# A change to a kernel

A Trainium2 kernel in raw Bass. Each change is traced through the code before it is run; then its result is given, and at the end why.

## The inputs

From the reference program:

~~~python
kernel_name = 'mk_seq_preln_d1_jaxref_r8_1b1e2f'
_drawn_inputs = setup_inputs
def setup_inputs(seed: int=0):
    np.random.seed(seed)
    _w = jnp.asarray
    def _L0_attn_setup():
        import jax, jax.numpy as jnp
        import numpy as np
        B, T, D = (2, 256, 128)
        H = 16
        HD = D // H
        key = jax.random.key(seed)
        ks = jax.random.split(key, 6)
        s = D ** (-0.5)
        x = jax.random.normal(ks[0], (B, T, D), dtype=jnp.float32)
        Wq = jax.random.normal(ks[1], (D, D), dtype=jnp.float32) * s
        Wk = jax.random.normal(ks[2], (D, D), dtype=jnp.float32) * s
        Wv = jax.random.normal(ks[3], (D, D), dtype=jnp.float32) * s
        Wo = jax.random.normal(ks[4], (D, D), dtype=jnp.float32) * s
        bo = jnp.zeros((D,), dtype=jnp.float32)
        return {'x': x, 'Wq': Wq, 'Wk': Wk, 'Wv': Wv, 'Wo': Wo, 'bo': bo}
    _L0_attn_in = _L0_attn_setup()
    def _L0_ffn_setup():
        import jax, jax.numpy as jnp
        import numpy as np
        TEMPERATURE = 1.0
        TOPK = 2
        key = jax.random.key(seed)
        ks = jax.random.split(key, 6)
        S, B, H, F, E = (256, 4, 128, 512, 8)
        x = jax.random.normal(ks[0], (S, B, H), dtype=jnp.float32)
        gate_w = jax.random.normal(ks[1], (E, H), dtype=jnp.float32) * (1.0 / np.sqrt(H))
        w1 = jax.random.normal(ks[2], (E, H, F), dtype=jnp.float32) * (1.0 / np.sqrt(H))
        b1 = jnp.zeros((E, F), dtype=jnp.float32)
        w2 = jax.random.normal(ks[3], (E, F, H), dtype=jnp.float32) * (1.0 / np.sqrt(F))
        b2 = jnp.zeros((E, H), dtype=jnp.float32)
        return {'x': x, 'gate_w': gate_w, 'w1': w1, 'b1': b1, 'w2': w2, 'b2': b2}
    _L0_ffn_in = _L0_ffn_setup()
    _d = {'L0_attn_x': _L0_attn_in['x'], 'L0_attn_Wq': _L0_attn_in['Wq'], 'L0_attn_Wk': _L0_attn_in['Wk'], 'L0_attn_Wv': _L0_attn_in['Wv'], 'L0_attn_Wo': _L0_attn_in['Wo'], 'L0_attn_bo': _L0_attn_in['bo'], 'L0_ffn_gate_w': _L0_ffn_in['gate_w'], 'L0_ffn_w1': _L0_ffn_in['w1'], 'L0_ffn_b1': _L0_ffn_in['b1'], 'L0_ffn_w2': _L0_ffn_in['w2'], 'L0_ffn_b2': _L0_ffn_in['b2']}
    _x0 = _d['L0_attn_x']
    _d['L0_attn_x'] = jax.random.normal(jax.random.fold_in(jax.random.key(seed), 1), (8, 512, 128), dtype=_x0.dtype)
    del _x0
    return _d
def setup_inputs(seed=0):
    import zlib
    import numpy as np
    out = dict(_drawn_inputs(seed))
    spreads = {'L0_attn_bo': (0.0, 0.1), 'L0_ffn_b1': (0.0, 0.274), 'L0_ffn_b2': (0.0, 0.1)}
    factors = {}
    for name, (base, spread) in spreads.items():
        noise = np.random.default_rng([zlib.crc32(name.encode()), seed]).standard_normal(out[name].shape)
        drawn = base * np.exp(spread * noise) if base else spread * noise
        out[name] = jnp.asarray(drawn.astype(out[name].dtype))
    for name, factor in factors.items():
        out[name] = (out[name] * factor).astype(out[name].dtype)
    return out
~~~

## The kernel

This version passes the check below. Parts that the changes do not touch are left out, as marked.

~~~python
from contextlib import ExitStack
import concourse.bass as bass
from concourse import mybir
F32 = mybir.dt.float32
BF16 = mybir.dt.bfloat16
U32 = mybir.dt.uint32
I32 = mybir.dt.int32
ALU = mybir.AluOpType
ACT = mybir.ActivationFunctionType
AX_X = mybir.AxisListType.X
P = 128
BATCH, T, D = 8, 512, 128
HEADS = 16
HD = D // HEADS
CH = T // P
TILES = BATCH * CH
GROUPS = 4
# ... lines 18 to 28 stand in the diff
NEG = -3.0e38
E, F, TOPK = 8, 512, 2
FC = F // P
KNOWN = 5
SORTED = (KNOWN, BATCH - 1, BATCH)
LISTS = len(SORTED)
FULL_BLOCKS = tuple(n * T // P for n in SORTED)
CAP = FULL_BLOCKS[-1] + 1
EMPTY = E * CAP
SLOT_ENDS = tuple((n * T * TOPK + E * (P - 1)) // P for n in SORTED)
NSLOTS = SLOT_ENDS[-1]
FIRST_SLOTS = -(-(KNOWN * T * TOPK - E * (P - 1)) // P)
SLOTS = (FIRST_SLOTS, NSLOTS - FIRST_SLOTS)
ROOT_MAGIC = float(0x5F3759DF)
TOKEN, BEST = D, D + 1
# ... lines 44 to 49 left out
ROUNDS = -(-NSLOTS // ROUND)
# ... lines 51 to 55 left out
SCATTERS6 = {slot: 1 + number for number, slot in enumerate(range(1, 14, 2))}
SCATTERS = {slot: number for number, slot in enumerate((15, 17, 18, 20, 21, 23, 24, 25))}
# ... lines 58 to 62 left out
def late_batch(b):
    return int(b >= KNOWN)
def on_ring_of(tasks, bank):
    return len(range(bank, tasks, RING))
def on_ring(n, end):
# ... lines 68 to 75 stand in the diff
NSCORE = len(SCORE_TASKS)
PE_MASKED = 3
PROB_TASKS = (
    [[(0, h, 0)] for h in range(GH)]
    + [[(1, h, 0), (3, h, 3 * P)] for h in range(GH)]
    + [[(2, h, 0), (2, h + 1, 2 * P)] for h in range(0, GH, 2)]
)
NPROB = len(PROB_TASKS)
PT_OF = {(i, h): n * T + c0 for n, task in enumerate(PROB_TASKS) for i, h, c0 in task}
PT_COLS = NPROB * T
NORMALISE = [(0, 9), (1, 2), (1, 4), (1, 6)]
KEY_BLOCKS = (0, 1, 3, 2)
def at_least(eng, sem, n):
    if not isinstance(n, int) or n > 0:
        eng.wait_ge(sem, n)
def score_turn(s, a):
    return (s * NSCORE + a) % RING, (s * NSCORE + a) // RING
def prob_turn(s, n):
    return (s * NPROB + n) % RING, (s * NPROB + n) // RING
AHEAD_QKV = 2
def layer(nc, x, wq, wk, wv, wo, bo, gate_w, w1, b1, w2, b2, out):
    with ExitStack() as ctx:
# ... lines 98 to 101 left out
        def sem(name):
            return ctx.enter_context(nc.semaphore(name))
        def sems(name, n):
            return [sem(f"{name}{i}") for i in range(n)]
# ... lines 106 to 119 left out
        identb = sb("identb", [P, P], BF16)
        mask_row = sb("mask_row", [P, T], BF16)
        mask_qk = mask_row[:, T - P:]
        own = sb("own", [P, GH], BF16)
        zeros = sb("zeros", [P, 1])
        xn = sb("xn", [P, 2, CH, D])
        xnT = sb("xnT", [P, 2, T])
        qrest = sb("qrest", [P, 2, T])
        krest = sb("krest", [P, 2, T])
        pad_row = sb("pad_row", [P, XW])
        qparts = sb("qparts", [P, 2, PARTS, T], BF16)
        kparts = sb("kparts", [P, 2, PARTS, T], BF16)
        v_all = sb("v_all", [P, TILES, D + E])
        Qs = sb("Qs", [P, GROUPS, GH, T], BF16)
        Ks = sb("Ks", [P, GROUPS, GH, T], BF16)
        Vs = sb("Vs", [P, GROUPS, CH, GH, VW])
        PT = sb("PT", [P, PT_COLS])
        maxs = sb("maxs", [P, 2, CH, GH])
        mrest = sb("mrest", [P, 2, CH, GH])
        mparts = sb("mparts", [P, 2, CH, PARTS, GH], BF16)
        shiftT = sb("shiftT", [SHIFTS, 2, T], BF16)
        Os = sb("Os", [P, 2, T])
        rsum = sb("rsum", [P, CH, GH])
# ... lines 143 to 161 left out
        base = cst[:, INT0[1]:INT0[2]]
# ... lines 163 to 201 left out
        y_t = Qs[:, :, :, :].rearrange("p g h t -> p (g h t)").bitcast(F32)[:, 0:Y_RING * D].rearrange("p (n d) -> p n d", n=Y_RING)
# ... lines 203 to 206 left out
        token_y = nc.dram_tensor("token_y", [YROWS, D], F32, kind="Internal").ap()
        q_dram = nc.dram_tensor("q_parts", [BATCH, GROUPS, PARTS, HD * GH, T], BF16, kind="Internal").ap()
        k_dram = nc.dram_tensor("k_parts", [BATCH, PARTS, GROUPS, HD * GH, T], BF16, kind="Internal").ap()
        psS = ps("psS", [P, RING, 512])
        psT = ps("psT", [P, RING, 512])
# ... lines 212 to 214 left out
        late = psS[:, 1, :]
        banks = [psT[:, 0, :], psT[:, 1, :], psT[:, 2, :], psS[:, 2, :]]
        xT_bank, q_bank, k_bank, v_bank = (
            (psO[:, :], psT[:, 2, :]), (psT[:, 0, :], psO[:, :]), (psT[:, 1, :], psS[:, 2, :]), (psM[:, :], psS[:, 1, :]))
        x_in, w_in, wo_in, gate_in = sems("x_in", BATCH), sem("w_in"), sem("wo_in"), sem("gate_in")
        wperm, consts, const_step = sem("wperm"), sem("consts"), sem("const_step")
        slots_set, rows_cleared, zeros_set = sem("slots_set"), sem("rows_cleared"), sem("zeros_set")
        ln = sem("ln")
        var_done, std_done = sem("var_done"), sem("std_done")
        xn_ready, xT_ready, xT_copied = sem("xn_ready"), sem("xT_ready"), sem("xT_copied")
        q_ready, q_first, q_rest, q_second, qsplit_done = (
            sem(n) for n in ("q_ready", "q_first", "q_rest", "q_second", "qsplit_done"))
        k_ready, k_first, k_rest, k_second, ksplit_done = (
            sem(n) for n in ("k_ready", "k_first", "k_rest", "k_second", "ksplit_done"))
        v_ready, v_copied = sem("v_ready"), sem("v_copied")
        q_stored, k_stored = sems("q_stored", 2), sems("k_stored", 2)
        xb_done = sem("xb_done")
        qk_loaded, shift_loaded = sems("qk_loaded", GROUPS), sems("shift_loaded", GROUPS)
        v_loaded = sem("v_loaded")
        scores_ready, scores_used = sems("scores_ready", RING), sems("scores_used", RING)
        shift_step, shift_split = sem("shift_step"), sems("shift_split", 2)
        shiftT_ready, shiftT_copied = sem("shiftT_ready"), sem("shiftT_copied")
        prob_ready, prob_done, masked = sems("prob_ready", RING), sems("prob_done", RING), sem("masked")
        pv_first, pv_done = sem("pv_first"), sem("pv_done")
        heads_copied, headsT_ready, rsum_done, normed = (sem(n) for n in ("heads_copied", "headsT_ready", "rsum_done", "normed"))
        attnT_ready, attnT_copied, o_ready, x2_done = (sem(n) for n in ("attnT_ready", "attnT_copied", "o_ready", "x2_done"))
        out_done, pool_turn, sp_turn = sem("out_done"), sem("pool_turn"), sem("sp_turn")
        moe_in, turned_ready, turned_copied = sem("moe_in"), sem("turned_ready"), sem("turned_copied")
        x_score_step, x_scored, scored, scaled = (sem(n) for n in ("x_score_step", "x_scored", "scored", "scaled"))
        pads_set, xs_cleared, filled = sem("pads_set"), sem("xs_cleared"), sem("filled")
        roots_ready, stats_done, moments_done, guess_step, root_step = (
            sem(n) for n in ("roots_ready", "stats_done", "moments_done", "guess_step", "root_step"))
        best_step, second_step, place_step, full_step = (sem(n) for n in ("best_step", "second_step", "place_step", "full_step"))
        counts_kept, blocks_listed = sem("counts_kept"), sem("blocks_listed")
        iotas, sort_consts, tokens_set = sem("iotas"), sem("sort_consts"), sem("tokens_set")
        xn2_ready, xn2_last, logits_kept = sem("xn2_ready"), sem("xn2_last"), sem("logits_kept")
        picks_done, ranks_ready, ranks_kept, placed, routed, exp_done = (
            sem(n) for n in ("picks_done", "ranks_ready", "ranks_kept", "placed", "routed", "exp_done"))
        scattered, combined, best_added = sems("scattered", 2), sem("combined"), sem("best_added")
        results_loaded, tile_loaded = sems("results_loaded", BATCH - 1), sems("tile_loaded", CH)
        row_found, xs_loaded = sem("row_found"), sems("xs_loaded", ROUND)
# ... lines 256 to 273 stand in the diff
            for c in range(first, first + CH // 2):
                t = TILES - CH + c
                rows = token_y[t * P * TOPK:(t + 1) * P * TOPK, :].rearrange("(p k) d -> p (k d)", k=TOPK)
                eng.dma_start(yg[BATCH - 1][:, c, :, :].rearrange("p k d -> p (k d)"), rows).then_inc(tile_loaded[c], 16)
        def expert_reader(eng):
            words, experts = {}, {}
            def expert_of(i, at):
                k = at // ROUND
                if k not in words:
                    words.clear()
                    words[k] = eng.value_load(turns[0:1, k:k + 1], min_val=0, max_val=E ** DIGITS - 1)
                if i not in experts:
                    experts.pop(i - 3, None)
                    experts[i] = eng.snap(words[k] // E ** (i - k * ROUND) % E, min_val=0, max_val=E - 1)
# ... lines 288 to 291 left out
        def _(sp):
            x_v = x.rearrange("b (c p) d -> b p c d", p=P)
            sp.dma_start(x_all[:, 0:CH, :], x_v[0]).then_inc(x_in[0], 16)
            for dst, src in ((wq_sb, wq), (wk_sb, wk), (wv_sb, wv)):
                sp.dma_start(dst[:, 0:D], src).then_inc(w_in, 16)
# ... lines 297 to 303 left out
            def store_q(b):
                u = b % 2
                sp.wait_ge(qsplit_done, b + 1)
                for g in range(GROUPS):
                    sp.dma_start(q_dram[b, g].rearrange("i r t -> r i t"),
                                 qparts[g * 32:(g + 1) * 32, u, :, :]).then_inc(q_stored[u], 16)
            def store_k(b):
                u = b % 2
                sp.wait_ge(ksplit_done, b + 1)
# ... lines 313 to 320 stand in the diff
            sp.wait_ge(q_stored[0], Q_STORES)
            load_q(sp, 0, 0)
            sp.wait_ge(k_stored[0], K_STORES)
            load_k(sp, 0, 0, range(PARTS - 1))
# ... lines 325 to 332 left out
            def clear_pads(e):
                sp.wait_ge(filled, 1)
                row = sp.value_load(fill[0:1, e:e + 1], min_val=0, max_val=EMPTY * P - P)
                sp.dma_start(xs_dram[bass.ds(row, P), :], pad_row[:, :]).then_inc(xs_cleared, 16)
# ... lines 337 to 341 left out
            def step(b, g, last):
# ... lines 343 to 353 left out
                if not last:
                    bank, turn = prob_turn(s, NPROB - 1)
                    sp.wait_ge(prob_ready[bank], turn + 1)
# ... lines 357 to 365 left out
            def load(i):
# ... lines 367 to 374 left out
                at_least(sp, xs_turned, i - ROUND + 1)
                at_least(sp, row_found, i - ROUND + 1)
                block_of = sp.value_load(block_no[0:1, i:i + 1], min_val=0, max_val=EMPTY)
                sp.dma_start(xs_t[:, n, :], xs_dram[bass.ts(block_of, P), :]).then_inc(xs_loaded[n], 16)
            def results_of(b, end):
                for n in range(Y_RING):
                    sp.wait_ge(y_scattered[n], on_ring(n, end) * 16)
                rows = token_y[b * CH * P * TOPK:(b + 1) * CH * P * TOPK, :].rearrange("(t p k) d -> p t (k d)", p=P, k=TOPK)
                sp.dma_start(yg[b].rearrange("p t k d -> p t (k d)"), rows).then_inc(results_loaded[b], 16)
# ... lines 384 to 408 left out
        def _(pool):
            def own_wait():
                pool.sem_inc(pool_turn, 1)
            pool.memset(identf[:, :], 0.0).then_inc(const_step, 1)
            pool.memset(identb[:, :], 0.0).then_inc(const_step, 1)
            pool.memset(mask_row[:, :], 0.0).then_inc(const_step, 1)
            pool.memset(own[:, :], 0.0).then_inc(const_step, 1)
            pool.memset(center[:, :], -1.0 / D).then_inc(const_step, 1)
            pool.memset(zeros[:, :], 0.0).then_inc(zeros_set, 1)
            pool.wait_ge(const_step, 5)
            for m, one in ((identf, 1.0), (identb, 1.0), (center, 1.0 - 1.0 / D)):
                pool.affine_select(out=m[:, :], in_=m[:, :], compare_op=ALU.not_equal, fill=one, base=0,
# ... lines 421 to 434 stand in the diff
            pool.memset(tri[:, :], 0.0).then_inc(const_step, 1)
# ... lines 436 to 442 stand in the diff
            for i, (pattern, first) in enumerate([([[1, E]], -E), ([[CAP * P, E]], 0), ([[CAP, E]], 0),
                                                  ([[CAP * P, E], [P, CAP - 1]], 0), ([[1, SLOTS[1]]], 0)]):
                pool.iota(ints[:, INT0[i]:INT0[i + 1]], pattern=pattern, base=first, channel_multiplier=0).then_inc(iotas, 1)
            def third_k(b):
# ... lines 447 to 450 left out
            def add_bias(b):
# ... lines 452 to 454 left out
                pool.tensor_tensor(xs, xs, bo_b[:, :].unsqueeze(1).to_broadcast([P, CH, D]), ALU.add).then_inc(xb_done, 1)
            def score_x(b):
                tiles = slice(b * CH, (b + 1) * CH)
# ... lines 458 to 463 left out
                pool.tensor_tensor(x_scores[:, tiles, :], v_all[:, tiles, D:D + E],
                                   std[:, tiles].unsqueeze(2).to_broadcast([P, CH, E]), ALU.mult).then_inc(x_score_step, 1)
                pool.wait_ge(x_score_step, b + 1)
                pool.tensor_tensor(x_scores[:, tiles, :], x_scores[:, tiles, :],
                                   gate_bo[:, :].unsqueeze(1).to_broadcast([P, CH, E]), ALU.add).then_inc(x_scored, 1)
            def load_v(b, g):
                own_wait()
                for c in range(CH):
                    last = pool.tensor_copy(Vs[:, g, c, :, 0:HD],
                                            v_all[:, b * CH + c, g * 32:(g + 1) * 32].rearrange("p (h d) -> p h d", d=HD))
                last.then_inc(v_loaded, 1)
            def mask(s, i):
                bank, turn = prob_turn(s, max(n for n, task in enumerate(PROB_TASKS) if i in [piece[0] for piece in task]))
                pool.wait_ge(prob_done[bank], turn + 1)
                own_wait()
                c0, apart = PT_OF[i, 0], PT_OF[i, 1] - PT_OF[i, 0]
                first = c0 // apart * apart
                square = PT[:, first:first + GH * apart].rearrange("p (h n) -> p h n", h=GH)[:, :, c0 - first:c0 - first + P]
                pool.affine_select(out=square, in_=square, compare_op=ALU.is_ge, fill=0.0, base=0,
                                   pattern=[[0, GH], [1, P]], channel_multiplier=-1).then_inc(masked, 1)
            def split_shift(s, g):
                par = g % 2
                bank, turn = score_turn(s, NSCORE - 1)
                pool.wait_ge(scores_used[bank], turn + 1)
                at_least(pool, shiftT_ready, s - 1)
# ... lines 489 to 509 left out
            def step(b, g, first, last):
                s = b * GROUPS + g
                if last and g > 0:
                    bank, turn = prob_turn(s, 2)
                    pool.wait_ge(prob_done[bank], turn + 1)
# ... lines 515 to 536 left out
                    score_x(b + AHEAD_QKV)
                if b >= 2 and not (last and g > 0):
                    scatter(b - 2, 2 * g)
                if last and 0 < g < 3:
                    scatter(b - 2, 3 * g)
# ... lines 542 to 548 stand in the diff
            third_k(1)
            pool.wait_ge(wo_in, 2 * 16)
            add_bias(0)
            add_bias(1)
            score_x(0)
# ... lines 554 to 566 left out
                store_y(i)
                if i in SCATTERS6:
                    scatter(BATCH - 2, SCATTERS6[i])
                if i in SCATTERS:
                    scatter(BATCH - 1, SCATTERS[i])
# ... lines 572 to 582 stand in the diff
            def copy_xn(b, bank):
                act.wait_ge(xT_ready, b + 1)
                at_least(act, k_ready, b - 1 if b < AHEAD_QKV else b)
                act.activation(xnT[:, min(b, 1), :], bank, ACT.Copy).then_inc(xT_copied, 1)
            def first_q(b, bank):
                act.wait_ge(q_ready, b + 1)
                at_least(act, q_stored[b % 2], b // 2 * Q_STORES)
                act.activation(qparts[:, b % 2, 0, :], bank, ACT.Copy, scale=SCALE).then_inc(q_first, 1)
            def second_q(b):
                act.wait_ge(q_rest, b + 1)
                act.activation(qparts[:, b % 2, 1, :], qrest[:, b % 2, :], ACT.Copy).then_inc(q_second, 1)
            def first_k(b, bank):
                act.wait_ge(k_ready, b + 1)
                at_least(act, k_stored[b % 2], b // 2 * K_STORES)
                act.activation(kparts[:, b % 2, 0, :], bank, ACT.Copy).then_inc(k_first, 1)
            def second_k(b):
                act.wait_ge(k_rest, b + 1)
                act.activation(kparts[:, b % 2, 1, :], krest[:, b % 2, :], ACT.Copy).then_inc(k_second, 1)
            def copy_v(b, bank):
                act.wait_ge(v_ready, b + 1)
                act.activation(v_all[:, b * CH:(b + 1) * CH, 0:D], bank.rearrange("p (c d) -> p c d", d=D), ACT.Copy)\
                    .then_inc(v_copied, 1)
            def copy_v_scores(b):
                act.wait_ge(v_ready, b + 1)
                for n, bank in enumerate((psO, psM)):
                    t0 = b * CH + n * CH // 2
                    last = act.activation(v_all[:, t0:t0 + CH // 2, :].rearrange("p c d -> p (c d)"),
                                          bank[:, 0:CH // 2 * (D + E)], ACT.Copy)
                last.then_inc(v_copied, 1)
            act.wait_ge(zeros_set, 1)
            for g in range(2):
                clear_rows(Qs, g)
                clear_rows(Ks, g)
            root(0, CH, 1)
            for g in range(2, GROUPS):
                clear_rows(Qs, g)
            copy_xn(0, xT_bank[0])
            root(CH, 2 * CH, 2)
            for g in range(2, GROUPS):
                clear_rows(Ks, g)
# ... lines 623 to 634 left out
            act.activation(turned[:, :], psO[:, 0:TURNED], ACT.Copy).then_inc(turned_copied, 1)
            act.wait_ge(turned_ready, 2)
            act.activation(wv_sb[:, D:D + E], psO[:, TURNED:TURNED + E], ACT.Copy).then_inc(turned_copied, 1)
            act.wait_ge(rows_cleared, 2 * GROUPS)
            act.wait_ge(k_stored[0], K_STORES)
            load_k(act, 0, 0, range(PARTS - 1, PARTS))
            root(2 * CH, TILES, 3)
            act.wait_ge(turned_ready, 3)
            act.activation(wo_sb[:, D:D + E], psO[:, TURNED + E:TURNED + 2 * E], ACT.Copy)
            act.activation(gate_bo[:, :], psO[:, TURNED + 2 * E:TURNED + 3 * E], ACT.Copy)
# ... lines 645 to 651 stand in the diff
                bank, turn = prob_turn(s, n)
                act.wait_ge(prob_ready[bank], turn + 1)
                if n == 0:
                    at_least(act, pv_first, s)
                if n == GH:
                    at_least(act, pv_done, s)
                act.activation(PT[:, n * T:(n + 1) * T], psT[:, bank, :], ACT.Exp).then_inc(prob_done[bank], 1)
            def copy_heads(s, g):
                act.wait_ge(pv_done, s + 1)
                at_least(act, headsT_ready, s - 1)
                act.activation(Os[:, g % 2, :], psO[:, :], ACT.Copy).then_inc(heads_copied, 1)
# ... lines 663 to 669 stand in the diff
                act.wait_ge(attnT_ready, b + 1)
                at_least(act, o_ready, 2 * b)
                act.activation(xnT[:, 0, :], bank, ACT.Copy).then_inc(attnT_copied, 1)
            def normalise(b, c):
                t = b * CH + c
# ... lines 675 to 713 left out
            def copy_xs(i):
                act.wait_ge(xs_turned, i + 1)
                at_least(act, h_ready, i - 1)
                act.activation(xsT[:, i % 2, :], psS[:, 0, 0:P], ACT.Copy).then_inc(xsT_copied, 1)
            def copy_w1(i, e):
                at_least(act, h_ready, i - 1)
                act.activation(w1_t[:, i % 2, :], w1_sb[:, bass.ds(e, 1), :].rearrange("p a f -> p (a f)"), ACT.Copy)\
                    .then_inc(w1_copied, 1)
            def relu(i, e):
                act.wait_ge(h_ready, i + 1)
                at_least(act, y_ready, i - 1)
# ... lines 725 to 755 left out
        def _(pe):
# ... lines 757 to 771 left out
            def make_v_scores(b):
                for c in range(CH):
                    bank, c0 = (psO, psM)[c // 2], c % 2 * (D + E)
                    last = pe.matmul(bank[:, c0:c0 + D + E], xnT[:, 1, c * P:(c + 1) * P], wv_sb[:, :], start=True, stop=True)
# ... lines 776 to 800 left out
            pe.matmul(psO[:, TURNED + E:TURNED + 2 * E], woT, gate, start=True, stop=True)
            pe.matmul(psO[:, TURNED + 2 * E:TURNED + 3 * E], boT, gate, start=True, stop=True)
            for t in range(AHEAD_QKV * CH):
                last = pe.matmul(psO[:, TURNED + (3 + t) * E:TURNED + (4 + t) * E],
                                 xnT[:, t // CH, t % CH * P:(t % CH + 1) * P], gate, start=True, stop=True)
# ... lines 806 to 832 stand in the diff
                if i == KEY_BLOCKS[0]:
                    at_least(pe, heads_copied, s)
                    pe.wait_ge(v_loaded, s + 1)
                    at_least(pe, normed, s)
                    made = s // GROUPS + AHEAD_QKV
                    if made < BATCH:
                        pe.wait_ge((xT_copied, q_rest, v_copied, k_rest)[g], made + 1)
                cols = T - i * P
                for h in range(GH):
                    c0 = PT_OF[i, h]
                    last = pe.matmul(psO[h * VW:(h + 1) * VW, i * P:T], Vs[:, g, i, h, :], PT[:, c0:c0 + cols],
# ... lines 844 to 848 left out
            def turn_shift(s, b, g):
                pe.wait_ge(shift_split[g % 2], b * 2 + g // 2 + 1)
                for j in range(CH):
                    last = pe.transpose(psM[0:SHIFTS, j * P // 2:(j + 1) * P // 2].bitcast(BF16),
                                        mparts[:, g % 2, j, :, :].rearrange("p i h -> p (i h)"), identb[:, :])
                last.then_inc(shiftT_ready, 1)
            def turn_heads(s, g, bank):
                pe.wait_ge(heads_copied, s + 1)
                at_least(pe, normed, s)
# ... lines 858 to 865 left out
            def project(b, half, bank):
                pe.wait_ge(attnT_copied, b + 1)
                for n in range(CH // 2):
                    c = half * CH // 2 + n
# ... lines 870 to 872 left out
            def count_rows(b, bank):
                pe.wait_ge(picks_done, b + 1)
                pe.matmul(bank[:, 0:CH * E], tri[:, :], picks[:, :, :].rearrange("p c e -> p (c e)"), start=True, stop=False)
                for c in range(CH - 1):
                    later = CH - 1 - c
                    pe.matmul(bank[:, (c + 1) * E:CH * E].rearrange("p (c e) -> p c e", e=E), onesb[:, :],
                              picks[:, c:c + 1, :].to_broadcast([P, later, E]), start=False, stop=(later == 1))
# ... lines 880 to 882 left out
            def step(b, g, first, last):
                s = b * GROUPS + g
                ahead = (s + 2, b + (g + 2) // GROUPS, (g + 2) % GROUPS)
                more = not (last and g >= 2)
                before = not (first and g == 0)
# ... lines 888 to 895 stand in the diff
                            weigh(s - 1, (g + 3) % GROUPS, i)
                sc(0, 1)
                if before:
                    probs(s, b, g, 0)
                    probs(s, b, g, 1)
                sc(2)
                if g == 1 and not first:
                    pe.wait_ge(x2_done, 2 * b)
                if g == 0 and b >= 2:
                    pe.wait_ge(ranks_kept, b - 1)
                if g == 3 and last:
                    pe.wait_ge(ranks_kept, b)
# ... lines 908 to 917 stand in the diff
                if nxt:
                    pe.wait_ge(shiftT_copied, s + 2)
                made = b + AHEAD_QKV
                if g == 1 and made < BATCH:
# ... lines 922 to 933 stand in the diff
                    if first:
                        pe.wait_ge(turned_copied, 3)
                    turn_xn(made, psO[:, :])
                if g == 2 and made < BATCH:
                    pe.wait_ge(normed, s)
                    make_v_scores(made)
# ... lines 940 to 949 stand in the diff
                    if made < BATCH:
                        pe.wait_ge(xT_copied, made + 1)
                    project(b - 1, 1, psO)
            for a in range(NSCORE):
                scores(0, 0, 0, a)
            for a in range(NSCORE):
                scores(1, 0, 1, a)
# ... lines 957 to 963 stand in the diff
                for g in range(GROUPS):
                    step(b, g, b == 0, b == BATCH - 1)
            for i in KEY_BLOCKS:
                weigh(STEPS - 1, GROUPS - 1, i)
            for bank in range(RING):
                pe.wait_ge(scores_used[bank], on_ring_of(STEPS * NSCORE, bank))
                pe.wait_ge(prob_done[bank], on_ring_of(STEPS * NPROB, bank))
            expert_of = expert_reader(pe)
            def turn_xs(i):
                pe.wait_ge(xs_loaded[i % ROUND], (i // ROUND + 1) * 16)
                at_least(pe, xsT_copied, i)
                pe.transpose(psS[:, 0, 0:P], xs_t[:, i % ROUND, 0:D], identf[:, :]).then_inc(xs_turned, 1)
            def expand(i):
                pe.wait_ge(xsT_copied, i + 1)
                pe.wait_ge(w1_copied, i + 1)
                at_least(pe, relu_act, i - 1)
                at_least(pe, relu_dve, i - 1)
                for c in range(FC):
                    bank, c0 = banks[2 * (i % 2) + c // (FC // 2)], c % (FC // 2) * P
                    last = pe.matmul(bank[:, c0:c0 + P], w1_t[:, i % 2, c * P:(c + 1) * P], xsT[:, i % 2, :],
                                     start=True, stop=True)
                last.then_inc(h_ready, 1)
            def contract(i, e):
# ... lines 987 to 990 left out
                at_least(pe, y_copied, i - 1)
# ... lines 992 to 1022 left out
        def _(dve):
# ... lines 1024 to 1028 left out
            def row_stats(t0, t1):
                st, m = stats[:, t0:t1, :], mean[:, t0:t1]
                diff, sq, both, var = (lnt[:, i, t0:t1] for i in range(4))
# ... lines 1032 to 1034 left out
                link(dve.tensor_tensor(both, st[:, :, 2], st[:, :, 5], ALU.add))
                link(dve.tensor_scalar(sq, sq, 0.25, EPS, ALU.mult, ALU.add))
                link(dve.tensor_scalar(m, m, 0.5, None, ALU.mult))
                dve.scalar_tensor_tensor(var, both, 1.0 / D, sq, ALU.mult, ALU.add).then_inc(var_done, 1)
# ... lines 1039 to 1047 left out
            def first_norm(b, c):
                if c == 0:
                    at_least(dve, xT_ready, b - 1)
# ... lines 1051 to 1062 left out
            def rest_k(b, bank):
                dve.wait_ge(k_first, b + 1)
                at_least(dve, ksplit_done, b - 1)
# ... lines 1066 to 1072 left out
            for dst, src in ((wqp, wq_sb), (wkp, wk_sb)):
                dve.tensor_copy(dst[:, :].rearrange("p (g d h) -> p g d h", g=GROUPS, h=GH),
                                src[:, :].rearrange("p (g h d) -> p g d h", g=GROUPS, h=GH)).then_inc(wperm, 1)
# ... lines 1076 to 1099 left out
            def maxima(s, b, g, a):
                par = g % 2
                bank, turn = score_turn(s, a)
                if a == 0:
                    at_least(dve, shift_split[par], b * 2 + g // 2)
                dve.wait_ge(scores_ready[bank], turn + 1)
                (j, h, _), heads = SCORE_TASKS[a][0], len(SCORE_TASKS[a])
                src = psS[:, bank, 0:(j + 1) * P * heads]
                if heads > 1:
                    src = src.rearrange("p (h n) -> p h n", h=heads)
                if heads == 1 and s >= PE_MASKED:
                    dve.tensor_tensor_reduce(src, mask_row[:, (CH - 1 - j) * P:], src, 1.0, NEG, ALU.add, ALU.max,
                                             maxs[:, par, j, h:h + 1]).then_inc(scores_used[bank], 1)
                else:
                    dve.tensor_reduce(maxs[:, par, j, h:h + heads], src, AX_X, ALU.max).then_inc(scores_used[bank], 1)
            def norm(s, b, g, bank):
                dve.wait_ge(headsT_ready, s + 1)
                o = bank.rearrange("p (j h v) -> p j h v", j=CH, h=GH)
                dve.reciprocal(rsum[:, :, :], o[:, :, :, HD]).then_inc(rsum_done, 1)
                dve.wait_ge(rsum_done, s + 1)
                if g == 0:
                    at_least(dve, attnT_ready, b)
                dst = attn[:, :, g * 32:(g + 1) * 32].rearrange("p j (h d) -> p j h d", h=GH)
                dve.tensor_tensor(dst, o[:, :, :, 0:HD], rsum[:, :, :].unsqueeze(3).to_broadcast([P, CH, GH, HD]),
                                  ALU.mult).then_inc(normed, 1)
            def add_attention(b, half, bank):
                tiles = slice(b * CH + half * CH // 2, b * CH + (half + 1) * CH // 2)
                made = bank[:, 0:CH // 2 * (D + E)].rearrange("p (c d) -> p c d", d=D + E)
                dve.wait_ge(o_ready, 2 * b + half + 1)
                dve.wait_ge(x_scored, b + 1)
                dve.tensor_tensor(raw[:, half * CH // 2:(half + 1) * CH // 2, :], made[:, :, D:D + E], x_scores[:, tiles, :], ALU.add)\
                    .then_inc(scored, 1)
                dve.wait_ge(xb_done, b + 1)
                dve.tensor_tensor(x_all[:, tiles, :], made[:, :, 0:D], x_all[:, tiles, :], ALU.add).then_inc(x2_done, 1)
# ... lines 1134 to 1154 left out
            def refine_roots(b, n, part):
# ... lines 1156 to 1164 left out
                if part == 2:
                    dve.wait_ge(root_step, (b * 3 + n) * 3 + 2)
                    dst = rstd2[:, b * CH:(b + 1) * CH] if n == 2 else y
                    dve.scalar_tensor_tensor(dst, near2[:, :], 1.5, y, ALU.add, ALU.mult).then_inc(root_step, 1)
# ... lines 1169 to 1177 left out
            def keep_logits(b):
                scores = lg[:, b * CH:(b + 1) * CH, 0:E]
                dve.wait_ge(scored, 2 * (b + 1))
                link(dve.tensor_reduce(rmax[:, :], raw[:, :, :], AX_X, ALU.max))
                dve.tensor_tensor(scores, raw[:, :, :], wide(rmax[:, :]), ALU.subtract).then_inc(logits_kept, 1)
# ... lines 1183 to 1187 left out
            def best_expert(b, part):
                scores, best = lg[:, b * CH:(b + 1) * CH, 0:E], xn2[:, b * CH:(b + 1) * CH, BEST]
                if part == 0:
                    dve.scalar_tensor_tensor(rt[:, :, :], scores, 0.0, across(back), ALU.is_equal, ALU.mult).then_inc(best_step, 1)
# ... lines 1192 to 1197 left out
            def second_expert(b, part):
                scores, second = lg[:, b * CH:(b + 1) * CH, 0:E], lg[:, b * CH:(b + 1) * CH, E]
# ... lines 1200 to 1203 left out
                if part == 0:
                    dve.scalar_tensor_tensor(rest[:, :, :], oh[:, 0, :, :], NEG, scores, ALU.mult, ALU.add).then_inc(second_step, 1)
# ... lines 1206 to 1224 left out
            def place_rows(b, part):
                if part == 0:
                    dve.tensor_tensor(prod[:, :, :, :], oh[:, :, :, :],
                                      pos[:, :, :].unsqueeze(1).to_broadcast([P, TOPK, CH, E]), ALU.mult).then_inc(place_step, 1)
# ... lines 1229 to 1236 left out
            def keep_counts():
                dve.tensor_copy(known[:, :], base).then_inc(counts_kept, 1)
# ... lines 1239 to 1293 left out
            def last_blocks():
                dve.tensor_copy(fill[:, :], base).then_inc(filled, 1)
# ... lines 1296 to 1309 left out
            def last_experts(part):
                dst = expert[:, SLOTS[0]:NSLOTS]
# ... lines 1312 to 1329 left out
            def pack_experts(p, half):
                r0, r1 = (ROUNDS0 + (ROUNDS,))[p:p + 2]
# ... lines 1332 to 1338 left out
                if half == 1:
                    dve.tensor_copy(turns[:, r0:r1], words).then_inc(routed, 1)
# ... lines 1341 to 1345 left out
            def step(b, g, first, last):
                s = b * GROUPS + g
                ahead = (s + 2, b + (g + 2) // GROUPS, (g + 2) % GROUPS)
                more = not (last and g >= 2)
# ... lines 1350 to 1430 left out
            def relu(i, e):
                dve.wait_ge(h_ready, i + 1)
                at_least(dve, y_ready, i - 1)
                for c in range(FC // 2, FC):
                    c0 = (c - FC // 2) * P
# ... lines 1436 to 1541 left out
def kernel(**inputs):
# ... lines 1543 to 1547 left out
    for name in _INS:
        a = np.ascontiguousarray(inputs[name])
        arrays[f"in_{name}"] = a
        args.append(nc.dram_tensor(f"in_{name}", a.shape, mybir.dt.from_np(a.dtype), kind="ExternalInput").ap())
    for i, (shape, dtype) in enumerate(_OUTS):
        args.append(nc.dram_tensor(f"out_{i}", shape, mybir.dt.from_np(np.dtype(dtype)), kind="ExternalOutput").ap())
# ... lines 1554 to 1556 left out
~~~

## The check

Each version is built for the chip and then run in the instruction-level simulator with its race detector on. The run must end, and the outputs must be finite and agree with the reference within bounds. A version can fail by a data race, a semaphore race, a deadlock, NaN or inf, wrong values, a read of memory that it has not written, or a refusal by the build. The simulator fills memory that was never written with NaN and refuses most reads of bytes that still belong to an earlier tile.

## Change 1, to the kernel above

~~~diff
--- before.py
+++ after.py
@@ -18,11 +18,11 @@
 GH = HEADS // GROUPS
 STEPS = BATCH * GROUPS
 PARTS = 3
-PART_ROWS = (0, 64, 32)
-QK_ROWS = 96
-SHIFT0 = 96
+FIRST_ROWS = ((0, 24, 48), (64, 88, 112))
+MAX_ROWS = (slice(0, 64), slice(64, 128))
+SHIFT_ROWS = (96, 32)
 SHIFTS = PARTS * GH
-ST_ROWS = SHIFT0 + SHIFTS
+ST_ROWS = (SHIFT_ROWS[0] + SHIFTS, 128)
 VW = 32
 SCALE = float(HD) ** -0.5
 EPS = 1e-5
@@ -68,8 +68,8 @@
     return len(range(n, end, Y_RING))
 RING = 3
 SCORE_TASKS = (
-    [[(3, h, 0)] for h in range(GH)]
-    + [[(2, h, 0)] for h in range(GH)]
+    [[(3, h, 0)] for h in (0, 2, 1, 3)]
+    + [[(2, h, 0)] for h in (0, 2, 1, 3)]
     + [[(0, h, h * P) for h in range(GH)]]
     + [[(1, h, 0), (1, h + 1, 2 * P)] for h in range(0, GH, 2)]
 )
@@ -256,18 +256,29 @@
         xs_turned, xsT_copied, w1_copied, h_ready, relu_act, relu_dve, y_ready, y_copied = (
             sem(n) for n in ("xs_turned", "xsT_copied", "w1_copied", "h_ready", "relu_act", "relu_dve", "y_ready", "y_copied"))
         y_scattered = sems("y_scattered", Y_RING)
-        QK_LOADS = 2 * PARTS * 16
+        QK_LOADS = 2 * (2 * PARTS + 1) * 16
         Q_STORES, K_STORES = GROUPS * 16, 16
         TURNED = E + E * FC + 2 * P
-        def rows_of(dst, g, a):
-            return dst[PART_ROWS[a]:PART_ROWS[a] + HD * PARTS, g, :, :].rearrange("r h t -> r (h t)")
+        def heads_of(half):
+            return slice(half * GH // 2, (half + 1) * GH // 2)
+        def places(dst, g, a):
+            r0, r1 = FIRST_ROWS[0][a], FIRST_ROWS[1][a]
+            both = [(0, range(PARTS), r0)] + ([(1, range(PARTS), r1)] if a < PARTS - 1 else
+                                             [(1, range(PARTS - 1), r1), (1, range(PARTS - 1, PARTS), 0)])
+            for half, parts, row in both:
+                yield half, parts, dst[row:row + HD * len(parts), g, heads_of(half), :].rearrange("r h t -> r (h t)")
         def load_k(eng, b, g, parts=range(PARTS)):
             for a in parts:
-                eng.dma_start(rows_of(Ks, g, a), k_dram[b, a, g].rearrange("(d h) t -> d (h t)", h=GH).unsqueeze(1)
-                              .to_broadcast([HD, PARTS, GH * T])).then_inc(qk_loaded[g], 16)
+                rows = k_dram[b, a, g].rearrange("(d h) t -> d h t", h=GH)
+                for half, copies, dst in places(Ks, g, a):
+                    src = rows[:, heads_of(half), :].rearrange("d h t -> d (h t)")
+                    eng.dma_start(dst, src.unsqueeze(0).to_broadcast([len(copies), HD, GH // 2 * T])).then_inc(qk_loaded[g], 16)
         def load_q(eng, b, g):
+            rows = q_dram[b, g].rearrange("i (d h) t -> i d h t", h=GH)
             for a in range(PARTS):
-                eng.dma_start(rows_of(Qs, g, a), q_dram[b, g].rearrange("i (d h) t -> d i (h t)", h=GH)).then_inc(qk_loaded[g], 16)
+                for half, parts, dst in places(Qs, g, a):
+                    src = rows[parts[0]:parts[-1] + 1, :, heads_of(half), :].rearrange("i d h t -> (i d) (h t)")
+                    eng.dma_start(dst, src).then_inc(qk_loaded[g], 16)
         def last_results(eng, first):
             for n in range(Y_RING):
                 eng.wait_ge(y_scattered[n], on_ring(n, NSLOTS) * 16)
@@ -313,8 +324,9 @@
                 sp.dma_start(k_dram[b].rearrange("i g r t -> (g r) i t"), kparts[:, u, :, :]).then_inc(k_stored[u], 16)
             def load_shift(s, g):
                 sp.wait_ge(shiftT_copied, s + 1)
-                sp.dma_start(Qs[SHIFT0:SHIFT0 + SHIFTS, g, :, :],
-                             shiftT[:, g % 2, :].unsqueeze(1).to_broadcast([SHIFTS, GH, T])).then_inc(shift_loaded[g], 16)
+                for half, row in enumerate(SHIFT_ROWS):
+                    sp.dma_start(Qs[row:row + SHIFTS, g, heads_of(half), :],
+                                 shiftT[:, g % 2, :].unsqueeze(1).to_broadcast([SHIFTS, GH // 2, T])).then_inc(shift_loaded[g], 16)
             store_q(0)
             store_k(0)
             sp.wait_ge(rows_cleared, 2 * GROUPS)
@@ -421,14 +433,14 @@
                                    pattern=[[-1, P]], channel_multiplier=1).then_inc(consts, 1)
             pool.affine_select(out=mask_qk[:, :], in_=mask_qk[:, :], compare_op=ALU.is_ge, fill=NEG, base=0,
                                pattern=[[-1, P]], channel_multiplier=1).then_inc(consts, 1)
-            for i in range(PARTS):
+            for i in range(2 * PARTS):
                 pool.affine_select(out=own[:, :], in_=own[:, :], compare_op=ALU.not_equal, fill=-1.0,
-                                   base=-(SHIFT0 + i * GH), pattern=[[-1, GH]], channel_multiplier=1)\
+                                   base=-(SHIFT_ROWS[i % 2] + i // 2 * GH), pattern=[[-1, GH]], channel_multiplier=1)\
                     .then_inc(const_step, 1)
                 pool.wait_ge(const_step, 6 + i)
             pool.wait_ge(xn_ready, 1)
             pool.memset(Vs[:, :, :, :, :], 0.0).then_inc(const_step, 1)
-            pool.wait_ge(const_step, 9)
+            pool.wait_ge(const_step, 12)
             pool.memset(Vs[:, :, :, :, HD:HD + 1], 1.0).then_inc(const_step, 1)
             pool.memset(gaps[:, LISTS * E - 1:], float(EMPTY)).then_inc(sort_consts, 1)
             pool.memset(pad_row[:, 0:D], 0.0).then_inc(pads_set, 1)
@@ -436,7 +448,7 @@
             pool.memset(expert[:, :], 0.0).then_inc(sort_consts, 1)
             pool.memset(onesb[:, :], 1.0).then_inc(sort_consts, 1)
             pool.memset(ones_e[:, :], 1.0).then_inc(sort_consts, 1)
-            pool.wait_ge(const_step, 11)
+            pool.wait_ge(const_step, 14)
             pool.affine_select(out=tri[:, :], in_=tri[:, :], compare_op=ALU.is_ge, fill=1.0, base=0,
                                pattern=[[-1, P]], channel_multiplier=1).then_inc(sort_consts, 1)
             pool.iota(token2i[:, :], pattern=[[P * TOPK, TILES + 1]], base=0, channel_multiplier=TOPK).then_inc(iotas, 1)
@@ -542,7 +554,7 @@
                 if last and g == 3:
                     scatter(b - 1, 0)
             third_k(0)
-            pool.wait_ge(const_step, 10)
+            pool.wait_ge(const_step, 13)
             pool.wait_ge(v_copied, 1)
             for g in range(GROUPS):
                 load_v(0, g)
@@ -572,11 +584,13 @@
         @block.scalar
         def _(act):
             def own_rows(g):
-                act.activation(Ks[96:128, g, :, :], own[96:128, :].unsqueeze(2).to_broadcast([32, GH, T]), ACT.Copy)\
-                    .then_inc(slots_set, 1)
+                for half, row in enumerate(SHIFT_ROWS):
+                    act.activation(Ks[row:row + 32, g, heads_of(half), :],
+                                   own[row:row + 32, heads_of(half)].unsqueeze(2).to_broadcast([32, GH // 2, T]), ACT.Copy)\
+                        .then_inc(slots_set, 1)
             def clear_rows(dst, g):
-                rows = dst[0:QK_ROWS, g, :, :].rearrange("p h t -> p (h t)").bitcast(F32)
-                act.activation(rows, zeros[0:QK_ROWS, 0:1].to_broadcast([QK_ROWS, GH * T // 2]), ACT.Copy).then_inc(rows_cleared, 1)
+                rows = dst[:, g, :, :].rearrange("p h t -> p (h t)").bitcast(F32)
+                act.activation(rows, zeros[:, 0:1].to_broadcast([P, GH * T // 2]), ACT.Copy).then_inc(rows_cleared, 1)
             def root(t0, t1, n):
                 act.wait_ge(var_done, n)
                 act.activation(std[:, t0:t1], lnt[:, 3, t0:t1], ACT.Sqrt).then_inc(std_done, 1)
@@ -645,7 +659,7 @@
             act.activation(v_all[:, 0:AHEAD_QKV * CH, D:D + E],
                            psO[:, TURNED + 3 * E:TURNED + (3 + AHEAD_QKV * CH) * E].rearrange("p (t e) -> p t e", e=E), ACT.Copy)\
                 .then_inc(turned_copied, 1)
-            act.wait_ge(const_step, 8)
+            act.wait_ge(const_step, 11)
             for g in range(GROUPS):
                 own_rows(g)
             def exps(s, n):
@@ -663,7 +677,7 @@
             def copy_shift(s, b, g):
                 act.wait_ge(shiftT_ready, s + 1)
                 if b is not None:
-                    act.wait_ge(shift_loaded[(g + 2) % GROUPS], (b + 1) * 16)
+                    act.wait_ge(shift_loaded[(g + 2) % GROUPS], (b + 1) * 2 * 16)
                 act.activation(shiftT[:, g % 2, :], psM[0:SHIFTS, 0:T // 2].bitcast(BF16), ACT.Copy)\
                     .then_inc(shiftT_copied, 1)
             def copy_attention(b, bank):
@@ -806,27 +820,37 @@
             last.then_inc(turned_ready, 1)
             pe.wait_ge(k_rest, 2)
             pe.wait_ge(v_copied, 2)
-            def scores(s, b, g, a):
-                bank, turn = score_turn(s, a)
-                at_least(pe, scores_used[bank], turn)
-                if a == 0:
-                    pe.wait_ge(qk_loaded[g], (b + 1) * QK_LOADS)
-                for j, h, c0 in SCORE_TASKS[a]:
-                    n = (j + 1) * P
-                    alone = len(SCORE_TASKS[a]) == 1 and s >= PE_MASKED
-                    last = pe.matmul(psS[:, bank, c0:c0 + n], Qs[0:QK_ROWS, g, h, j * P:n], Ks[0:QK_ROWS, g, h, 0:n],
-                                     start=True, stop=alone)
-                    if not alone:
-                        last = pe.matmul(psS[:, bank, c0 + n - P:c0 + n], identb[:, :], mask_qk[:, :], start=False, stop=True)
-                last.then_inc(scores_ready[bank], 1)
+            def scores(s, b, g, *tasks):
+                made = []
+                for a in tasks:
+                    bank, turn = score_turn(s, a)
+                    at_least(pe, scores_used[bank], turn)
+                    if a == 0:
+                        pe.wait_ge(qk_loaded[g], (b + 1) * QK_LOADS)
+                    made.append([(bank, j, h, c0) for j, h, c0 in SCORE_TASKS[a]])
+                for pieces in zip(*made):
+                    for task, (bank, j, h, c0) in zip(tasks, pieces):
+                        n = (j + 1) * P
+                        rows = MAX_ROWS[h // (GH // 2)]
+                        alone = len(SCORE_TASKS[task]) == 1 and s >= PE_MASKED
+                        last = pe.matmul(psS[:, bank, c0:c0 + n], Qs[rows, g, h, j * P:n], Ks[rows, g, h, 0:n],
+                                         start=True, stop=alone)
+                        if alone:
+                            last.then_inc(scores_ready[bank], 1)
+                    for task, (bank, j, h, c0) in zip(tasks, pieces):
+                        n = (j + 1) * P
+                        if len(SCORE_TASKS[task]) > 1 or s < PE_MASKED:
+                            last = pe.matmul(psS[:, bank, c0 + n - P:c0 + n], identb[:, :], mask_qk[:, :], start=False, stop=True)
+                            if h == SCORE_TASKS[task][-1][1]:
+                                last.then_inc(scores_ready[bank], 1)
             def probs(s, b, g, n):
                 bank, turn = prob_turn(s, n)
                 at_least(pe, prob_done[bank], turn)
                 if n == 0:
-                    pe.wait_ge(shift_loaded[g], (b + 1) * 16)
+                    pe.wait_ge(shift_loaded[g], (b + 1) * 2 * 16)
                 for i, h, c0 in PROB_TASKS[n]:
-                    last = pe.matmul(psT[:, bank, c0:c0 + T - i * P], Ks[0:ST_ROWS, g, h, i * P:(i + 1) * P],
-                                     Qs[0:ST_ROWS, g, h, i * P:T], start=True, stop=True)
+                    last = pe.matmul(psT[:, bank, c0:c0 + T - i * P], Ks[0:ST_ROWS[h // (GH // 2)], g, h, i * P:(i + 1) * P],
+                                     Qs[0:ST_ROWS[h // (GH // 2)], g, h, i * P:T], start=True, stop=True)
                 last.then_inc(prob_ready[bank], 1)
             def weigh(s, g, i):
                 pe.wait_ge(masked, s * CH + KEY_BLOCKS.index(i) + 1)
@@ -888,8 +912,7 @@
                 nxt = not (last and g == GROUPS - 1)
                 def sc(*tasks):
                     if more:
-                        for a in tasks:
-                            scores(*ahead, a)
+                        scores(*ahead, *tasks)
                 def weighed(*blocks):
                     if before:
                         for i in blocks:
@@ -908,10 +931,10 @@
                 weighed(*KEY_BLOCKS)
                 if nxt:
                     turn_shift(s + 1, b + (g + 1) // GROUPS, (g + 1) % GROUPS)
-                sc(3)
+                sc(3, 4)
                 if before:
                     probs(s, b, g, 2)
-                sc(4, 5)
+                sc(5)
                 probs(s, b, g, 3)
                 if before:
                     turn_heads(s - 1, (g + 3) % GROUPS, psO)
@@ -922,12 +945,11 @@
                     make_q(made, psM[:, :])
                 if g == 3 and made < BATCH:
                     make_k(made, psM[:, :])
-                sc(6)
+                sc(6, 7)
                 probs(s, b, g, 4)
                 probs(s, b, g, 5)
-                sc(7)
+                sc(8)
                 probs(s, b, g, 6)
-                sc(8)
                 if g == 0 and not first:
                     turn_attention(b - 1, psM)
                 if g == 0 and made < BATCH:
@@ -940,10 +962,9 @@
                 if g == (2 if last else 3) and not first:
                     pe.wait_ge(normed, s)
                     count_rows(b - 1, psO)
-                sc(9)
+                sc(9, 10)
                 probs(s, b, g, 7)
                 probs(s, b, g, 8)
-                sc(10)
                 probs(s, b, g, 9)
                 if g == 0 and not first:
                     project(b - 1, 0, psM)
@@ -957,7 +978,7 @@
                 if a == 2:
                     turn_shift(0, 0, 0)
                 if a == 5:
-                    pe.wait_ge(slots_set, GROUPS)
+                    pe.wait_ge(slots_set, 2 * GROUPS)
                 if a >= 8:
                     probs(0, 0, 0, a - 8)
             for b in range(BATCH):
~~~

### Trace

1. The hunks in order.
- Constants: new `FIRST_ROWS`, `MAX_ROWS`, `SHIFT_ROWS = (96, 32)`, `ST_ROWS = (108, 128)`.
- `SCORE_TASKS`: single-head tasks in head order 0, 2, 1, 3.
- `QK_LOADS = 224`; `places`, `load_k`, `load_q` fill `Qs`/`Ks` per head half, on `qk_loaded`.
- `load_shift`: two DMAs, rows 96 and 32, on `shift_loaded`.
- Pool: six selects on `own`; `const_step` waits raised by 3.
- ACT: `own_rows` makes two writes on `slots_set`; `clear_rows` covers 128 partitions; waits raised.
- PE: `scores` takes several tasks on `psS` banks and 64-row operands; `probs` uses `ST_ROWS`.
- PE schedule: `sc(3, 4)`, `sc(5)`, `sc(6, 7)`, `sc(8)`, `sc(9, 10)`; `slots_set` wait 8.

2. Row layout, HD = 8, PARTS = 3. Half 0 (heads 0, 1): a = 0 rows 0-23, a = 1 rows 24-47, a = 2 rows 48-71; shift rows 96-107. Half 1 (heads 2, 3): a = 0 rows 64-87, a = 1 rows 88-111, a = 2 rows 112-127 (two parts) and rows 0-7 (third part); shift rows 32-43. `own_rows` writes `Ks` rows 96-127 for half 0 and rows 32-63 for half 1. No data row of the same half lies in those ranges, so writers stay disjoint.

3. Do Q and K rows pair up? The `load_q` source is ordered `(i d)`: row r0 + 8i + d holds Q part i. The `load_k` source is `[copies, HD, 2T]`, so the same row holds K part a, element d. Row a, i gives Q_i · K_a, all nine products per head. In `probs`, half 0 contracts rows 0-107 and half 1 rows 0-127; rows 72-95 (half 0), 8-31 and 44-63 (half 1) of `Qs` are zero from the widened `clear_rows`. The full sum is right.

4. The maximum uses `MAX_ROWS`. Half 0, rows 0-63, omits rows 64-71 (Q part 2 · K part 2). Half 1, rows 64-127, omits rows 0-7, the same product. It is the smallest term and only sets a shift that cancels in `norm` through `rsum`. Neither range includes its half's shift rows.

5. `own`: fill -1 where partition - base - h = 0. i = 0..5 gives bases 96, 32, 100, 36, 104, 40. Row 32 + 4j + h is -1 in column h; half 1 copies columns 2, 3 of rows 32-63, matching `shiftT` row 4j + h. Partition starts 32 and 96 with 32 partitions sit on quadrant edges.

6. Counts. `places` yields 2, 2, 3 DMAs: 7 for Q, 7 for K, 14 × 16 = 224 = `QK_LOADS`. The first load splits as SP 7 + 4 and ACT 3, again 14. `const_step`: 5 memsets, selects give 6..11 (ACT waits 11), `Vs` zero 12, `Vs` ones 13, `tri` memset 14. Pool reaches the wait for 13 after its own wait for 14. `shift_loaded` rises 32 per load against waits of (b + 1) × 32. `slots_set` reaches 8. `scores_ready`: an `alone` task increments once; any other task increments on the mask matmul of its last head, once. `own_rows` now overwrites cleared rows; `act.wait_ge(rows_cleared, 2 * GROUPS)` comes earlier on ACT and orders it.

7. Do the paired waits deadlock? Task a waits for the maxima of task a - 3. `sc(3, 4)` needs tasks 0, 1; `sc(6, 7)` needs 3, 4; `sc(9, 10)` needs 6, 7. All were issued earlier. DVE's step is left out, so its interleaving with PE is not traced.

8. Shapes of the new DMA operands. `rows[parts[0]:parts[-1] + 1, :, heads_of(half), :].rearrange("i d h t -> (i d) (h t)")`: strides are i = 32T, d = 4T, h = T. Since 8 × 4T = 32T, `(i d)` merges, and `(h t)` is a contiguous 2T. `dst` merges `(h t)` likewise. For a `load_k` DMA the destination is [24, 1024] and the source [3, 8, 1024]: equal element counts, the same form as the old [24, 2048] against [8, 3, 2048]. The source repeat of stride 0 is allowed; the Trainium skill, "DMA: Bandwidth & Descriptors", says a source may repeat.

9. Row tiles into PSUM. Before, every `scores` matmul contracted rows 0-95. Now heads 0, 1 use rows 0-63 and heads 2, 3 rows 64-127, two different row tiles of the array, since the tile row follows the operands' start partition. The Trainium skill, "PSUM — Partial Sum Buffer", states that different row tiles may not write one bank at the same time, that software must synchronise them, and that two such writes into one bank and quadrant raise a collision. Which matmuls share a bank?

10. Paired tasks. NSCORE = 4 + 4 + 1 + 2 = 11. Tasks a and a + 1 take banks differing by 1 mod 3. `sc(0, 1)` is heads 0, 2; `sc(3, 4)` heads 3, 0; `sc(6, 7)` heads 1, 3; `sc(9, 10)` heads 0/1 against 2/3. Each pair goes to two banks, and reuse of a bank passes through `scores_used`. These close.

11. Task 8 is `[(0, h, h * P) for h in range(GH)]`: four heads in one bank, columns 0, 128, 256, 384. First trip s = 0: bank (0 × 11 + 8) % 3 = 2. PE issues: h0 rows 0-63, mask; h1 rows 0-63, mask; h2 rows 64-127, mask; h3 rows 64-127, mask. All write 128 output partitions of `psS[:, 2, :]`. The only waits in `scores` precede the first piece; no semaphore stands between h1 and h2. The mask matmul between them, `identb` with 128 rows, writes the same bank and is queued in order only. The Trainium skill, "TensorE: Matmul & The Clock Gate", gives matmuls in-order start and end, and also shows matmuls of different row groups running overlapped; order alone therefore does not separate the row-0 and row-64 writes. Whether a full-array matmul in between drains the array, the Trainium skill does not say. The h2 matmul at row 64 also follows directly on a row-0-based write into the bank. The same occurs at s = 1 (bank 1) and s = 31 (bank 349 % 3 = 1).

12. Accumulation bits in task 8: each `start=True` clears the bank's bits, then its mask adds on columns just written; earlier heads are complete. Values would be right if the writes were separated.

13. Weighing. Layout, counts and shapes agree. The open hazard is step 11: writes from row tiles 0 and 64 into one `psS` bank with no semaphore between them, present on every schedule and first met in the prologue call `scores(0, 0, 0, 8)`. The interposed mask matmul leaves some doubt. A PSUM bank conflict is the expected first failure.

Verdict before the run: it fails with a data race (chance of passing: 36 in 100).

### Result

The version failed with a data race.

~~~text
PsumBankConflict: PSUM bank conflict (core 0): PE WRITE(psS) and the earlier PE WRITE(psS) both use PSUM bank 2, partitions 0-31, and nothing orders them: the earlier instruction is PE instruction #54 and engine PE is only synchronized with PE instructions through #47. PSUM collision: two Tensor Engine matmuls from different row tiles (stationary operands at SBUF partitions 0 and 64, tiling mode 64x128) write the same PSUM bank quadrant (partitions 0-127 and 0-127) without ordering. The PE array runs different row tiles of one tiling mode concurrently; on trn2 this is NRT error 1004 (PSUM_COLLISION) at 4 or more fp32 columns per matmul and silently wrong sums at 1-2 columns.
Prior Instruction I-7670 :  PE Matmult out=[dt.float32@psS_set+1152:[[1536, 128], [1, 128]]] in=[dt.bfloat16@Ks_set+512:[[8192, 64], [1, 128]], dt.bfloat16@Qs_set+512:[[8192, 64], [1, 128]]] start_tensor_calc=True stop_tensor_calc=False tile_size=(64, 128) tile_position=(0, 0) 
Current Instruction I-7672 :  PE Matmult out=[dt.float32@psS_set+1280:[[1536, 128], [1, 128]]] in=[dt.bfloat16@Ks_set+525312:[[8192, 64], [1, 128]], dt.bfloat16@Qs_set+525312:[[8192, 64], [1, 128]]] start_tensor_calc=True stop_tensor_calc=False tile_size=(64, 128) tile_position=(64, 0) 
~~~

## Trying a fix

Step 11 found this. The message's writes at `psS_set+1152` and `+1280` are heads 1 and 2 of task 8, at row tiles 0 and 64 of bank 2. A repair must make PE wait for head 1's completion before head 2's matmul; `maxima` then keeps its task numbers.

~~~diff
--- before.py
+++ after.py
@@ -257,4 +257,5 @@
             sem(n) for n in ("xs_turned", "xsT_copied", "w1_copied", "h_ready", "relu_act", "relu_dve", "y_ready", "y_copied"))
         y_scattered = sems("y_scattered", Y_RING)
+        low_half_done = sem("low_half_done")
         QK_LOADS = 2 * (2 * PARTS + 1) * 16
         Q_STORES, K_STORES = GROUPS * 16, 16
@@ -833,4 +834,6 @@
                         n = (j + 1) * P
                         rows = MAX_ROWS[h // (GH // 2)]
+                        if h == GH // 2 and len(SCORE_TASKS[task]) == GH:
+                            pe.wait_ge(low_half_done, s + 1)
                         alone = len(SCORE_TASKS[task]) == 1 and s >= PE_MASKED
                         last = pe.matmul(psS[:, bank, c0:c0 + n], Qs[rows, g, h, j * P:n], Ks[rows, g, h, 0:n],
@@ -844,4 +847,6 @@
                             if h == SCORE_TASKS[task][-1][1]:
                                 last.then_inc(scores_ready[bank], 1)
+                            elif h == GH // 2 - 1:
+                                last.then_inc(low_half_done, 1)
             def probs(s, b, g, n):
                 bank, turn = prob_turn(s, n)
~~~

Task 8 runs once per `s`, in order, so its head 1 mask matmul raises the new count to `s + 1` before head 2 may start; matmuls complete in order, which covers head 0 too. Other tasks keep one half per bank. The wait depends only on earlier PE work, so it adds no deadlock. One more semaphore is needed. The remaining risk is a fault in the paired schedule against DVE's left-out step that this early stop hid. Chance of passing: 80 in 100.

The patched version passed the check.

The pass confirms that the wait on `low_half_done` orders heads 1 and 2 of task 8; the patched version was not run on a chip. The patch cures the fault. The try's "must make PE wait" is too strong: separate banks for the two halves would also do. Each other task of `scores` keeps to one half, and reuse of its bank passes through `scores_used`, so the printed code shows no other place to mend.

## Why change 1 failed

The rule stands in the message and in the Trainium skill, "PSUM — Partial Sum Buffer": different row tiles may not write one bank at the same time, and software has to synchronise them. Before the change, every Q by K matmul in `scores` contracted rows 0-95 from start partition 0, so heads 1 and 2 shared a row tile and queue order sufficed.

That page records error 1004 on trn2 for such overlapping writes at four or more columns, and these have 128. Whether the interposed full-array matmul prevents the overlap on a chip was not run.

The trace in hindsight. Step 11 decided it, and its bank for the prologue call at s = 0 agrees with the message. The counts of step 6 hold, as do 224 and 349 % 3 = 1. Step 9's "every `scores` matmul contracted rows 0-95" holds only for the Q by K matmuls: the `identb` mask matmul contracted 128 rows before the change as well. The result settles the doubt of steps 11 and 13 for the checker: the interposed mask matmul does not count as ordering. Step 7 left DVE's omitted step untraced; the patched version keeps `sc(3, 4)`, `sc(6, 7)` and `sc(9, 10)` and ended, so no deadlock arose there.

To carry over. When a change gives matmul operands start partitions in different row tiles, such as 0 and 64, list every PSUM bank and quadrant that receives writes from more than one row tile. For row tiles of one tiling mode, look for a semaphore wait or an explicit drain between those writes, or give each row tile its own bank; queue order and an interposed matmul do not satisfy the check.
